# A change to a kernel

A Trainium2 kernel in raw Bass. Each change is traced through the code before it is run; then its result is given, and at the end why.

## The inputs

From the reference program:

~~~python
kernel_name = 'mk_vit_tower_postln_d1_tok_img768_r4_0dd60a'
~~~

The reference program's inputs, by name, type and shape:

~~~text
x: float32 [64, 224, 224, 3]
L0_tok_W: float32 [768, 192]
L0_tok_b: float32 [192]
L0_tok_class_token: float32 [192]
L0_tok_pos_emb: float32 [197, 192]
L0_attn_w_attn: float32 [192, 576]
L0_attn_b_attn: float32 [576]
L0_attn_w_proj: float32 [192, 192]
L0_attn_b_proj: float32 [192]
L0_ffn_Wg: float32 [192, 8]
L0_ffn_W1: float32 [8, 192, 1024]
L0_ffn_W2: float32 [8, 512, 192]
~~~

## The kernel

This version passes the check below. Parts that the changes do not touch are left out, as marked.

~~~python
from contextlib import ExitStack
import concourse.bass as bass
from concourse import mybir
F32 = mybir.dt.float32
F32R = mybir.dt.float32r
F16 = mybir.dt.float16
BF16 = mybir.dt.bfloat16
I32 = mybir.dt.int32
U32 = mybir.dt.uint32
ALU = mybir.AluOpType
ACT = mybir.ActivationFunctionType
AX = mybir.AxisListType
P = 128
B, T, C = 64, 197, 192
N = B * T
NH, HD = 12, 16
KT = 768 // P
C2 = C - P
NPAIR = B // 2
TI = T + 1
TP = 2 * TI
T1 = TI - P
STEPS = NH
NSTEP = NPAIR * STEPS
E, K2 = 8, 2
# ... lines 26 to 29 left out
NSLOT = E * K2 * SEG
# ... lines 31 to 34 left out
VW = HD + 1
HM = HID // P
WCOLS = 2 * 2 * HID + HM * C
NWORDS = 256
TRIES = 3
# ... lines 40 to 53 stand in the diff
    names = [n for _, _, n, _ in PIECES]
    upto = names.index(before) if before else len(names)
    return sum(1 for _, st, _, b in PIECES[:upto] if b == bank and st in stages)
def uses_before(i, bank):
    if isinstance(i, int):
        return sum(uses(bank, stages_of(n)) for n in range(i))
# ... lines 60 to 64 left out
        for par in range(2):
# ... lines 66 to 68 left out
def wait(eng, sem, value):
    if not (isinstance(value, int) and value <= 0):
        eng.wait_ge(sem, value)
class Words:
    def __init__(self, eng, words):
        self.eng, self.words, self.n = eng, words, 0
    def wait(self, *waits):
        for sem, value in waits:
            wait(self.eng, sem, value)
        self.n += 1
        w = self.words
        self.eng.tensor_tensor(w[:, self.n:self.n + 1], w[:, 0:1], w[:, 0:1], ALU.add)
def is_step(n):
    return not isinstance(n, int) or 0 <= n < NSTEP
class Banks:
    def __init__(self, i, stages, full, drained):
        self.i, self.stages, self.full, self.drained = i, stages, full, drained
        self.bank = {name: b for _, _, name, b in PIECES}
# ... lines 87 to 91 left out
    def wait_free(self, eng, name):
        wait(eng, self.drained[self.bank[name]], self.count(name))
    def wait_full(self, eng, name):
        wait(eng, self.full[self.bank[name]], self.count(name) + 1)
    def is_drained(self, name):
        return self.drained[self.bank[name]], self.count(name) + 1
    def wait_drained(self, eng, name):
        wait(eng, *self.is_drained(name))
class Chain:
    def __init__(self, eng, sem, base):
        self.eng, self.sem, self.base, self.n = eng, sem, base, 0
# ... lines 103 to 105 left out
    def sync(self):
        wait(self.eng, *self.last())
    def last(self):
        return self.sem, self.base + self.n
def repeat(ap, n):
    s = list(ap.shape)
    return ap.unsqueeze(1).broadcast_to([s[0], n] + s[1:])
def attention_block(nc, d):
    with ExitStack() as ctx:
        def sb(name, shape, dt):
            return ctx.enter_context(nc.sbuf_tensor(name, shape, dt))
        def sem(name):
            return ctx.enter_context(nc.semaphore(name))
        wtok_hi, wtok_lo = (sb(n, [P, KT, 2 * P], F32R) for n in ("wtok_hi", "wtok_lo"))
# ... lines 120 to 125 left out
        addend = sb("addend", [P, 2, TI], F32)
# ... lines 127 to 129 left out
        ident = sb("ident", [P, P], F32)
# ... lines 131 to 136 left out
        zeros = sb("zeros", [P, C], F32)
        word_v, word_p = sb("word_v", [1, NWORDS], F32), sb("word_p", [1, NWORDS], F32)
        x = [sb(f"x{n}", [P, KT, TP], F32) for n in range(2)]
        x_hi, x_lo = (sb(n, [P, KT, TP], F32R) for n in ("x_hi", "x_lo"))
        ht = [sb(f"ht{n}", [P, TP], F32) for n in range(2)]
        h0_hi, h0_lo, h1 = (sb(n, [P, TP], F32R) for n in ("h0_hi", "h0_lo", "h1"))
# ... lines 143 to 152 left out
        rmax = [sb(f"rmax{n}", [P, 2, 2], F32) for n in range(2)]
        maxrow = [sb(f"maxrow{n}", [2, TI], F32R) for n in range(2)]
        p32 = [sb(f"p32_{n}", [P, 2, TI + T1], F32) for n in range(2)]
        p_hi = [sb(f"p_hi{n}", [P, 2, TI + T1], F16) for n in range(2)]
        p_lo = [sb(f"p_lo{n}", [P, 2, TI + T1], F16) for n in range(2)]
# ... lines 158 to 165 left out
        xt0, xt1 = sb("xt0", [P, TP], F32), sb("xt1", [C2, TP], F32)
        logit, top = sb("logit", [P, 4, E], F32), sb("top", [P, 4, E], F32)
        topi = sb("topi", [P, 4, E], U32)
        idf, rank, over, sl = (sb(n, [P, 4, K2], F32) for n in ("idf", "rank", "over", "sl"))
        slot = [sb(f"slot{n}", [P, 4, K2], I32) for n in range(2)]
        oh = sb("oh", [P, 4, K2, E], F32)
        ohb, acc = sb("ohb", [P, 4, K2 * E], BF16), sb("acc", [P, 5, K2 * E], BF16)
        pos, po = sb("pos", [P, 4, K2 * E], F32), sb("po", [P, 4, K2 * E], F32)
        carry = sb("carry", [P, K2 * E], F32)
# ... lines 175 to 181 stand in the diff
        s_whi, s_set = sem("weights_hi"), sem("buffers_set")
        s_blank, s_clear = sem("blank_ready"), sem("dram_cleared")
        full = [sem("general0_full"), sem("general1_full")]
        drained = [sem("general0_drained"), sem("general1_drained")]
# ... lines 186 to 191 stand in the diff
        s_d2, s_d3 = sem("vector_step2"), sem("vector_step3")
        s_s, s_m = sem("scores_full"), sem("max_ready")
        s_mt, s_mrow = sem("max_turned"), sem("max_row_ready")
        s_st, s_exp = sem("turned_scores_full"), sem("exp_ready")
        s_mask, s_phi, s_plo = sem("p_masked"), sem("p_hi_ready"), sem("p_lo_ready")
        s_pv, s_pvt, s_y = sem("pv_full"), sem("pv_taken"), sem("y_ready")
# ... lines 198 to 203 left out
        loads = [(wg0, "wg0"), (wg1, "wg1"), (bqk, "bqk"),
                 (bvp, "bvp"), (postab, "pos"), (biastab, "bias"), (selb, "sel"),
                 (row2b, "row2"), (ident, "ident"), (masks, "masks"), (iota8, "iota8"),
                 (kbase, "kbase"), (valid, "valid"), (tid, "tid")]
# ... lines 208 to 214 stand in the diff
            part = [vs[par][:, :, :, c, 0:HD] for c in range(3)]
            return (part, vh[par][:, :, 0:C].rearrange("p t (h e) -> p t h e", e=HD),
                    vrest[:].rearrange("p t (h e) -> p t h e", e=HD))
        block = ctx.enter_context(nc.Block())
        @block.sync
        def _(sp):
            sp.dma_start(wtok, d["wtok"]).then_inc(s_w, 16)
            sp.dma_start(raw, d["raw"]).then_inc(s_w, 16)
            for dst, name in loads:
# ... lines 224 to 233 stand in the diff
                    for n, (im, hf, _, _) in enumerate(TILES):
                        sp.dma_start(d["x1"][bass.ds(p * (2 * T) + (im * T + hf * P), REAL[n]), :],
                                     pay[par][0:REAL[n], n, 2:2 + C]).then_inc(s_st1[par], 16)
# ... lines 237 to 242 stand in the diff
                             (acc, 0.0), (carry, 0.0), (zeros, 0.0), (p32[0], 0.0), (p32[1], 0.0),
                             (pay[0], 0.0), (pay[1], 0.0), (vs[0], 0.0), (vs[1], 0.0), (blank, 0.0),
                             (word_v, 0.0), (word_p, 0.0)):
                pool.memset(t[:], value).then_inc(s_set, 1)
# ... lines 247 to 252 left out
            def x_rest(p, q, k):
                pool.wait_ge(s_xhi, p * KT + (k + 1))
                pool.tensor_tensor(x_lo[:, k], x[q][:, k], x_hi[:, k].bitcast(F32), ALU.subtract)\
                    .then_inc(s_xlo, 1)
# ... lines 257 to 260 left out
            def body(i, turn, par, stages):
                for s in range(STEPS):
                    n = (i - 1) * STEPS + s - 2
                    if (2 in stages or s < 2) and is_step(n):
                        b = s % 2
                        words.wait((s_exp, n + 1))
# ... lines 267 to 275 left out
                    if s < 8 and 4 in stages:
                        p, o = i - 3, 1 - par
                        t, k = s // 2, s % 2
                        if s == 0:
                            words.wait((s_clear, 16 * NCLEAR), (s_slot, p + 1))
                        first = 2 if k == 0 else 0
                        pool.indirect_dma_start(
                            d["lists"][:, :],
                            bass.IndirectOffsetOnAxis(ap=slot[o][0:REAL[t], t, k:k + 1], axis=0),
                            pay[o][0:REAL[t], t, first:first + ROW], None,
                            bounds_check=NSLOT - 1, oob_is_err=False).then_inc(s_sc[o], 16)
# ... lines 287 to 293 stand in the diff
                    if s in XSTEPS and 1 in stages:
                        x_rest(i + 1, 1 - par, s - XSTEPS[0])
                if 1 in stages:
                    part, v3, r3 = v_parts(par)
                    pool.wait_ge(s_vhi, i * 2 + 1)
                    pool.tensor_tensor(r3, v3, part[0], ALU.subtract).then_inc(s_vstep, 1)
                    pool.wait_ge(s_vhi, i * 2 + 2)
                    pool.tensor_tensor(part[2], r3, part[1], ALU.subtract).then_inc(s_vsplit, 1)
            run_bodies(pool, body)
            for par in range(2):
                pool.wait_ge(s_sc[par], NPAIR // 2 * 8 * 16)
        @block.scalar
        def _(act):
            act.wait_ge(s_blank, 2)
            act.wait_ge(s_set, SETS)
            for e in range(E):
                for k in range(K2):
                    at = (e * K2 + k) * SEG
                    dst = d["lists"][at:at + SEG, :].rearrange("(p a t) c -> p a (t c)", p=P, t=TRIES)
                    src = blank[:, k].rearrange("p t c -> p (t c)")
                    act.dma_start(dst, repeat(src, SEG // P // TRIES)).then_inc(s_clear, 16)
# ... lines 315 to 318 left out
            act.activation(sel[:].rearrange("p a b -> p (a b)"), selb[:], ACT.Copy).then_inc(s_const, 1)
# ... lines 320 to 326 left out
            act.activation(wtok_hi[:], wtok, ACT.Copy).then_inc(s_whi, 1)
            def x_round(q, k):
                act.activation(x_hi[:, k], x[q][:, k], ACT.Copy).then_inc(s_xhi, 1)
            act.wait_ge(s_x[0], 16)
            for k in range(KT):
                x_round(0, k)
            def twice(dst, src):
                return act.activation(dst[:].rearrange("p t (a b) -> p t a b", a=2),
                                      src[:, :, P:C].unsqueeze(2).broadcast_to([P, 4, 2, C2]), ACT.Copy)
            def hi_pair(g, name, dst, sem_):
                g.wait_full(act, name)
                act.activation(dst, G[g.bank[name]][:, 0:TP], ACT.Copy).then_inc(sem_, 1)
            def body(i, turn, par, stages):
                g = body_at(i)
                for s in range(STEPS):
# ... lines 342 to 348 stand in the diff
                        act.wait_ge(s_st, n - 1)
                        wait(act, s_plo, n - 3)
# ... lines 351 to 363 stand in the diff
                        elif name[:2] == "QK":
                            t = int(name[2:])
                            g.wait_full(act, name)
                            act.activation(qk_hi[t][:], src[:, 0:TP], ACT.Identity,
                                           bias=bqk[:, t:t + 1]).then_inc(s_hi1, 1)
                        elif name[:2] == "SL" and int(name[2:]) % 2 == 0:
# ... lines 370 to 372 left out
                            act.activation(dst[par][:, 2 * (q // 4) + q % 2, :], src[:, 0:TP], ACT.Copy)\
                                .then_inc(drained[g.bank[name]], 1)
                        elif name == "TR0":
                            g.wait_full(act, name)
                            act.activation(xt0[:], src[:, 0:TP], ACT.Copy)\
                                .then_inc(drained[g.bank[name]], 1)
                        elif name == "TR1":
                            g.wait_full(act, name)
                            act.activation(xt1[:], src[0:C2, 0:TP], ACT.Copy)\
                                .then_inc(drained[g.bank[name]], 1)
                        elif name == "RT":
                            act.wait_ge(s_dif, i - 1)
                            act.activation(ex[:], dif[:], ACT.Exp).then_inc(s_ex, 1)
                    if s == 3 and 3 in stages:
                        act.wait_ge(s_y, (i - 1) * 2)
                        twice(y_twice, y32[par]).then_inc(s_ytwice, 1)
                    if (2 in stages or s < 2) and is_step(n - 2):
                        act.wait_ge(s_mask, n * 2 - 2)
                        wait(act, s_pv, n - 3)
                        act.activation(p_hi[s % 2][:], p32[s % 2][:], ACT.Copy).then_inc(s_phi, 1)
# ... lines 393 to 399 stand in the diff
                    part, v3, r3 = v_parts(par)
                    g.wait_drained(act, "V2")
                    g.wait_drained(act, "V3")
                    act.activation(part[0], v3, ACT.Copy).then_inc(s_vhi, 1)
                    act.wait_ge(s_vstep, i + 1)
                    act.activation(part[1], r3, ACT.Copy).then_inc(s_vhi, 1)
# ... lines 406 to 408 left out
        def _(pe):
# ... lines 410 to 412 left out
            def turned(g, name, src, first, width=P):
                g.wait_free(pe, name)
                b = g.bank[name]
                for t, (_, _, col, rows) in enumerate(TILES):
                    mm = pe.transpose(G[b][0:width, col:col + rows],
                                      src[0:rows, t, first:first + width], ident[0:rows, 0:rows])
                mm.then_inc(full[b], 1)
            def five(out, lhs, rhs):
# ... lines 421 to 426 stand in the diff
                for s in range(STEPS):
                    n = (i - 1) * STEPS + s
                    im, j = s // 6, s % 6
                    c0 = im * TI
                    if 2 in stages:
                        if s == 0:
                            body_at(i - 1).wait_drained(pe, "SL10")
                            body_at(i - 1).wait_drained(pe, "SL11")
                        wait(pe, s_m, n)
                        for hh in range(2):
                            hp = slice(64 * hh, 64 * hh + 64)
# ... lines 438 to 440 left out
                            pe.matmul(S[0:T1, hh, P:P + TI], qs[pb][hp, j, c0 + P:c0 + TI],
                                      ks[pb][hp, j, c0:c0 + TI], start=True, stop=False)
                            mm = pe.matmul(S[0:T1, hh, 2 * P:2 * P + T1], identb[0:T1, 0:T1],
                                           maskb[0:T1, 0:T1], start=False, stop=True)
                        mm.then_inc(s_s, 1)
                    if (2 in stages or s < 1) and is_step(n - 1):
# ... lines 447 to 454 stand in the diff
                        im2, j2 = s2 // 6, s2 % 6
                        cc, b2 = im2 * TI, (pb if s >= 2 else par)
                        row = maxrow[s % 2]
                        pe.wait_ge(s_mrow, n - 1)
                        wait(pe, s_exp, n - 2)
                        for hh in range(2):
                            hp = slice(64 * hh, 64 * hh + 64)
                            pe.matmul(ST[:, hh, 0:TI], ks[b2][hp, j2, cc:cc + P],
                                      qs[b2][hp, j2, cc:cc + TI], start=True, stop=False)
                            pe.matmul(ST[:, hh, 0:TI], row2[:, hh, :], row[:], start=False, stop=True)
                            pe.matmul(ST[0:T1, hh, TI:TI + T1], ks[b2][hp, j2, cc + P:cc + TI],
                                      qs[b2][hp, j2, cc + P:cc + TI], start=True, stop=False)
                            mm = pe.matmul(ST[0:T1, hh, TI:TI + T1], row2[:, hh, 0:T1],
                                           row[:, P:TI], start=False, stop=True)
# ... lines 469 to 487 stand in the diff
                            else:
                                pe.wait_ge(s_ytwice, i - 1)
                                turned(g, name, y_twice, 0)
                        elif name[:2] == "TR":
                            if name == "TR0":
                                pe.wait_ge(s_x1, i - 1)
                                turned(g, name, pay[par], 2)
                            else:
                                turned(g, name, pay[par], 2 + P, C2 + 2)
                        elif name[:2] == "QK":
                            t = int(name[2])
                            if t == 0:
                                pe.wait_ge(s_hlo, (i + 1) * 2)
                            g.wait_free(pe, name)
                            w = slice(t * P, (t + 1) * P)
                            five(G[b][:, 0:TP],
                                 [wa_hi[:, 0, w], wa_hi[:, 0, w], wa_lo[:, 0, w], wa_hi[:, 1, w],
                                  wa_lo[:, 1, w]],
                                 [h0_hi[:], h0_lo[:], h0_hi[:], h1[:], h1[:]]).then_inc(full[b], 1)
                        elif name[:2] == "SL":
# ... lines 508 to 511 left out
                            for part in range(2):
                                mm = pe.matmul(G[b][:, 0:TP], sel[:, 4 * which + 2 * jj + part, :],
                                               (qk_lo if part else qk_hi)[t][:],
                                               start=(part == 0), stop=(part == 1))
                            mm.then_inc(full[b], 1)
                        elif name[0] == "V":
# ... lines 518 to 526 left out
                            pe.matmul(out, h1[:, c], wa_hi[:, 1, w], start=False, stop=True)\
                                .then_inc(full[b], 1)
                        elif name[:2] == "PR":
                            if name == "PR0":
                                g.wait_drained(pe, "TY0")
                                g.wait_drained(pe, "TY1")
                            g.wait_free(pe, name)
                            for hf in range(2):
                                _, _, col, rows = TILES[2 * int(name[2]) + hf]
                                c = slice(col, col + rows)
                                mm = five(G[b][0:rows, hf * C:(hf + 1) * C],
# ... lines 538 to 540 left out
                            mm.then_inc(full[b], 1)
                        elif name == "LG":
                            g.wait_drained(pe, "TR0")
                            g.wait_drained(pe, "TR1")
                            g.wait_free(pe, name)
                            for t, (_, _, col, rows) in enumerate(TILES):
                                o = G[b][0:rows, t * E:(t + 1) * E]
                                pe.matmul(o, xt0[:, col:col + rows], wg0[:], start=True, stop=False)
                                mm = pe.matmul(o, xt1[:, col:col + rows], wg1[:], start=False, stop=True)
                            mm.then_inc(full[b], 1)
                        elif name == "RT":
                            pe.wait_ge(s_dif, i - 1)
                            g.wait_free(pe, name)
                            w = 4 * K2 * E
                            pe.matmul(G[b][:, 0:w], onesb, acc[:, 0:4].rearrange("p a b -> p (a b)"),
                                      start=True, stop=False)
                            pe.matmul(G[b][:, 0:w], lowb, ohb[:].rearrange("p a b -> p (a b)"),
# ... lines 558 to 568 stand in the diff
                        for hh in range(2):
                            hd = 2 * j3 + hh
                            v0 = vs[b3][:, 2 * im3, hd].rearrange("p a b -> p (a b)")
                            v1 = vs[b3][0:T1, 2 * im3 + 1, hd].rearrange("p a b -> p (a b)")
                            o0 = PV[:, hh * 3 * VW:(hh + 1) * 3 * VW]
                            o1 = PV[0:T1, P + hh * 3 * VW:P + (hh + 1) * 3 * VW]
                            pe.matmul(o0, p_hi[q][:, hh, 0:P], v0, start=True, stop=False)
                            pe.matmul(o0, p_lo[q][:, hh, 0:P], v0, start=False, stop=True)
                            pe.matmul(o1, p_hi[q][:, hh, P:TI], v0, start=True, stop=False)
                            pe.matmul(o1, p_lo[q][:, hh, P:TI], v0, start=False, stop=False)
                            pe.matmul(o1, p_hi[q][0:T1, hh, TI:TI + T1], v1, start=False, stop=False)
                            mm = pe.matmul(o1, p_lo[q][0:T1, hh, TI:TI + T1], v1, start=False, stop=True)
                        mm.then_inc(s_pv, 1)
            run_bodies(pe, body)
        @block.vector
        def _(dve):
            dve.wait_ge(s_w, 16 * (len(loads) + 2))
            dve.tensor_tensor(addend[:], postab[:], biastab[:], ALU.add).then_inc(s_const, 1)
# ... lines 587 to 589 left out
            dve.tensor_tensor(wa_lo[:].rearrange("p a b -> p (a b)"), raw[:, 0:a],
                              wa_hi[:].rearrange("p a b -> p (a b)").bitcast(F32), ALU.subtract)
            dve.tensor_tensor(wp_lo[:].rearrange("p a b -> p (a b)"), raw[:, a:],
                              wp_hi[:].rearrange("p a b -> p (a b)").bitcast(F32), ALU.subtract)\
                .then_inc(s_wsplit, 1)
            dve.wait_ge(s_vhset, 1)
            dve.wait_ge(s_set, SETS)
            dve.wait_ge(s_const, READY)
            words = Words(dve, word_v)
# ... lines 599 to 604 stand in the diff
                p = i - 2
                ch = Chain(dve, s_d3, p * D3)
                pb = pay[par]
                for s in range(STEPS):
                    n = (i - 1) * STEPS + s
                    if 2 in stages:
                        dve.wait_ge(s_s, n + 1)
                        wait(dve, s_mt, n - 1)
                        q = s % 2
                        dve.tensor_reduce(rmax[q][:, 0, :], S[:, :, 0:P], AX.X, ALU.max, negate=True)
                        dve.tensor_reduce(rmax[q][0:T1, 1, :], S[0:T1, :, P:P + TI], AX.X, ALU.max,
                                          negate=True).then_inc(s_m, 1)
# ... lines 617 to 632 stand in the diff
                            rest(src, hi, lo, every if k == 0 else upper).then_inc(drained[b], 1)
                        elif name[:2] == "QK":
                            t = int(name[2])
                            dve.wait_ge(s_hi1, i * 5 + (t + 3))
                            dve.scalar_tensor_tensor(
                                out=qk_lo[t][:], in0=src[:, 0:TP], scalar=bqk[:, t:t + 1],
                                in1=qk_hi[t][:].bitcast(F32), op0=ALU.add, op1=ALU.subtract)\
                                .then_inc(drained[b], 1)
                        elif name[:2] == "SL" and int(name[2:]) % 2 == 1:
# ... lines 642 to 644 left out
                            dve.tensor_copy(dst[par][:, 2 * (q // 4) + q % 2, :], src[:, 0:TP])\
                                .then_inc(drained[b], 1)
                        elif name[0] == "V":
                            g.wait_full(dve, name)
                            wait(dve, s_vsplit, i - 1)
                            t = int(name[1])
                            rows = TILES[t][3]
                            dve.tensor_tensor(vh[par][0:rows, t, :], src[0:rows, 0:2 * C],
                                              bvp[0:rows, :], ALU.add).then_inc(drained[b], 1)
                        elif name[:2] == "PR":
# ... lines 655 to 661 left out
                            ins.then_inc(drained[b], 1)
                            if name == "PR1":
                                g.wait_drained(dve, "PR0")
                                g.wait_drained(dve, "PR1")
# ... lines 666 to 668 left out
                                words.wait(ch.last())
# ... lines 670 to 675 left out
                        elif name == "LG":
# ... lines 677 to 680 left out
                            dve.tensor_copy(dst[0:T1, :, 1], lv[0:T1, :, 1]).then_inc(drained[b], 1)
                            words.wait(g.is_drained("LG"))
# ... lines 683 to 685 left out
                            words.wait(ch.last())
# ... lines 687 to 705 left out
                        elif name == "RT":
# ... lines 707 to 712 left out
                            dve.tensor_tensor(carry[:], src[:, w:w + K2 * E], carry[:], ALU.add)\
                                .then_inc(drained[b], 1)
# ... lines 715 to 726 left out
                            ch.mark(dve.tensor_tensor(slot[par][:], sl[:], over[:], ALU.add))
                            dve.wait_ge(s_ex, p + 1)
                            ch.mark(dve.tensor_scalar(den[:], ex[:], 1.0, None, ALU.add))
                            ch.sync()
                            ch.mark(dve.reciprocal(pb[:, :, C + 2], den[:]))
                            ch.mark(dve.tensor_copy(pb[:, :, C + 3], tid[:]))
                            ch.mark(dve.tensor_scalar(pb[:, :, 1], tid[:], float(N), None, ALU.add))
                            ch.sync()
                            ch.mark(dve.tensor_scalar(tid[:], tid[:], float(2 * T), None, ALU.add))
# ... lines 736 to 745 stand in the diff
                            dve.wait_ge(s_sc[par], (turn - 1) * 8 * 16)
                        dve.wait_ge(s_rstd, p + 1)
                        for t in range(4):
# ... lines 749 to 759 stand in the diff
                        dve.wait_ge(s_pv, n - 2)
                        if j3 == 0:
                            wait(dve, s_y, (i - 1 if s >= 3 else i - 2) * 2 + im3)
                        for hf, rows in ((0, P), (1, T1)):
                            v = PV[0:rows, hf * P:hf * P + 6 * VW]\
                                .rearrange("p (h c d) -> p h d c", h=2, c=3)
                            ins = dve.tensor_reduce(ys[0:rows, hf, 2 * j3:2 * j3 + 2, :], v, AX.X, ALU.add)
                        ins.then_inc(s_pvt, 1)
                        if j3 == 5:
                            y = y32[1 - par if s >= 3 else par]
                            dve.wait_ge(s_pvt, n - 2)
                            done = (i - 1 if s >= 3 else i - 2) * 2 + (im3 + 1)
                            dve.reciprocal(rden[:], ys[:, :, :, HD]).then_inc(s_d2, 1)
                            dve.wait_ge(s_d2, done)
                            for hf in range(2):
                                ins = dve.tensor_tensor(
                                    y[:, 2 * im3 + hf, :].rearrange("p (h e) -> p h e", e=HD),
# ... lines 777 to 782 stand in the diff
    NC2 = 2 * CPE
    W1C = 2 * 2 * HID
    with ExitStack() as ctx:
        def sb(name, shape, dt):
            return ctx.enter_context(nc.sbuf_tensor(name, shape, dt))
        def sem(name):
            return ctx.enter_context(nc.semaphore(name))
        ident = sb("e_ident", [P, P], F32)
# ... lines 791 to 797 left out
        wt = [sb(f"wt{n}", [P, 3], F32) for n in range(4)]
# ... lines 799 to 808 left out
        XT = [ctx.enter_context(nc.psum_tensor(f"XT{n}", [P, 512], F32)) for n in range(2)]
# ... lines 810 to 830 left out
        def parts(j, e):
            cols, to = weight_piece(j)
            src = raw[e][:, cols]
# ... lines 834 to 838 left out
        def _(sp):
            sp.dma_start(ident[:], d["ident"]).then_inc(s_id, 16)
            for e in range(2):
                sp.dma_start(raw[e][:], d["wexp"][e]).then_inc(s_raw[e], 16)
            chunk_rows = d["lists"].rearrange("(n p t) c -> n p t c", p=P, t=3)
            with sp.Fori(0, E // 2) as it:
                for cc in range(NC2):
                    if cc < 2:
                        sp.wait_ge(s_split, it * NC2 + cc if cc else it * NC2)
                    else:
                        sp.wait_ge(s_split, it * NC2 + (cc - 1))
                    sp.dma_start(rows[cc % 2][:], chunk_rows[it * NC2 + cc])\
                        .then_inc(s_rows[cc % 2], 16)
                    if cc % CPE == 2:
                        e = cc // CPE
                        sp.wait_ge(s_wlo, it * 20 + 10 * (e + 1))
                        sp.dma_start(raw[e][:], d["wexp"][it * 2 + (e + 2)]).then_inc(s_raw[e], 16)
        @block.gpsimd
        def _(pool):
# ... lines 858 to 861 left out
            for j in range(10):
                src, hi, _ = parts(j, 0)
                pool.tensor_copy(hi, src).then_inc(s_whi, 1)
            def scatter(it, cc, t):
                n = 3 * cc + t
                words.wait((s_yout, it * (3 * NC2) + (n + 1)))
# ... lines 868 to 872 left out
            def columns_twice(it, cc):
                q, (x0, _, _) = cc % 2, layout(cc)
                words.wait((s_rows[q], it * (NC2 // 2 * 16) + 16 * (cc // 2 + 1)),
# ... lines 876 to 879 left out
            with pool.Fori(0, E // 2) as it:
                columns_twice(it, 0)
                for cc in range(NC2):
# ... lines 883 to 887 left out
                    words.wait((s_ug, it * (4 * NC2) + 4 * cc))
                    src, hi, _ = parts(j, e)
                    pool.tensor_copy(hi, src).then_inc(s_whi, 1)
# ... lines 891 to 895 left out
            for q in range(6):
                pool.wait_ge(s_out[q], 16 * (E // 2) * (NC2 // 2))
        @block.tensor
        def _(pe):
            pe.wait_ge(s_id, 16)
            def turn_rows(it, cc):
# ... lines 902 to 906 left out
                for t in range(3):
                    mm = pe.transpose(XT[1][:, t * P:(t + 1) * P], twice[cc % 2][:, t, :], ident[:])
                mm.then_inc(s_xt, 1)
            def first(it, cc, m):
# ... lines 911 to 919 left out
                for bank, c in ((GT[m % 2], HID + m * P), (UP[m % 2], m * P)):
                    w = slice(c, c + P)
                    for k, (a, b) in enumerate(((w1_hi[e][:, 0, w], x0_hi[q]), (w1_hi[e][:, 0, w], x0_lo[q]),
                                                (w1_lo[e][:, 0, w], x0_hi[q]), (w1_hi[e][:, 1, w], x1[q]),
                                                (w1_lo[e][:, 1, w], x1[q]))):
                        mm = pe.matmul(bank[:, 0:TILE3], a, b[:], start=(k == 0), stop=(k == 4))
                mm.then_inc(s_ug, 1)
            def second(it, cc, t):
# ... lines 928 to 936 left out
                for m in range(HM):
# ... lines 938 to 944 left out
                    if m == HM - 1:
                        mm = wide()
                mm.then_inc(s_y, 1)
# ... lines 948 to 959 left out
        def _(act):
            def rows_hi(it, cc):
                act.wait_ge(s_xt, it * NC2 + (cc + 1))
                act.activation(x0_hi[cc % 2][:], XT[0][:, 0:TILE3], ACT.Copy).then_inc(s_xhi, 1)
                act.activation(x1[cc % 2][:], XT[1][:, 0:TILE3], ACT.Copy).then_inc(s_xhi, 1)
            def y_lo(it, cc, t):
                n = 3 * cc + t
                act.wait_ge(s_y, it * (3 * NC2) + (n + 1))
                act.activation(ylo[n % 2][:], Y[n % 2][:, C:2 * C], ACT.Copy,
                               scale=wt[cc % 4][:, t:t + 1]).then_inc(s_ylo, 1)
            def hidden_hi(it, cc, m):
                act.wait_ge(s_a, it * (4 * NC2) + (4 * cc + m + 1))
                act.activation(a_hi[cc % 2][:, m], a32[m % 2][:], ACT.Copy).then_inc(s_ahi, 1)
# ... lines 973 to 988 left out
        def _(dve):
            def split_piece(k, j, e):
                dve.wait_ge(s_whi, k)
                src, hi, lo = parts(j, e)
                dve.tensor_tensor(lo, src, hi.bitcast(F32), ALU.subtract).then_inc(s_wlo, 1)
            for j in range(10):
                split_piece(j + 1, j, 0)
            def rows_lo(it, cc):
# ... lines 997 to 1008 left out
                dve.tensor_tensor(x1[q][C2:P, :], XT[1][C2:P, 0:TILE3], x1[q][C2:P, :].bitcast(F32),
                                  ALU.subtract).then_inc(s_split, 1)
            def y_out(it, cc, t):
# ... lines 1012 to 1015 left out
                dve.scalar_tensor_tensor(out=yout[q][:], in0=Y[n % 2][:, 0:C], scalar=wt[cc % 4][:, t:t + 1],
                                         in1=ylo[n % 2][:], op0=ALU.mult, op1=ALU.add).then_inc(s_yout, 1)
            def hidden_lo(it, cc, m):
                dve.wait_ge(s_ahi, it * (4 * NC2) + (4 * cc + m + 1))
                dve.tensor_tensor(a_lo[cc % 2][:, m], a32[m % 2][:], a_hi[cc % 2][:, m].bitcast(F32),
                                  ALU.subtract).then_inc(s_alo, 1)
# ... lines 1022 to 1039 left out
def last_block(nc, d, out):
# ... lines 1041 to 1044 left out
    RT = 5
    RP = REST // RT
    assert RP * RT == REST and RP <= P
    with ExitStack() as ctx:
        def sb(name, shape, dt):
            return ctx.enter_context(nc.sbuf_tensor(name, shape, dt))
        def sem(name):
            return ctx.enter_context(nc.semaphore(name))
# ... lines 1053 to 1080 left out
        def _(sp):
            def body(c, turn, q, rows, t):
                wait(sp, s_o, c - (NB - 1))
                for dst, v, ap, f in ((a, x_v, d["x1"], 0), (y0, y0_v, d["y"], 0), (y1, y1_v, d["y"], N)):
                    src = v[c] if rows == P else rest(ap, f)
                    sp.dma_start(dst[q][0:rows, 0:t, :], src).then_inc(s_in[q], 16)
            chunks(sp, body)
        @block.gpsimd
        def _(pool):
# ... lines 1090 to 1092 left out
            def power(c, q, rows, t):
                pool.wait_ge(s_var, c + 1)
                wait(pool, s_o, c - (NB - 1))
                pool.tensor_tensor(rstd[q][0:rows, 0:t], var[q][0:rows, 0:t], half[0:rows, 0:t],
                                   ALU.pow).then_inc(s_rstd, 1)
            def body(c, turn, q, rows, t):
                pool.wait_ge(s_in[q], (turn + 1) * 48)
                pool.tensor_tensor(a[q][0:rows, 0:t], a[q][0:rows, 0:t], y0[q][0:rows, 0:t],
                                   ALU.add).then_inc(s_sum, 1)
# ... lines 1102 to 1106 left out
        def _(dve):
# ... lines 1108 to 1114 left out
            def body(c, turn, q, rows, t):
                dve.wait_ge(s_sum, c + 1)
                dve.tensor_tensor(a[q][0:rows, 0:t], a[q][0:rows, 0:t], y1[q][0:rows, 0:t],
                                  ALU.add).then_inc(s_all, 1)
# ... lines 1119 to 1124 left out
                words.wait((s_stat, c + 1), (s_o, c - (NB - 1)))
# ... lines 1126 to 1134 left out
        def _(act):
            def body(c, turn, q, rows, t):
                wait(act, s_st[q], turn * 16)
# ... lines 1138 to 1156 left out
def kernel(x, L0_tok_W, L0_tok_b, L0_tok_class_token, L0_tok_pos_emb, L0_attn_w_attn,
           L0_attn_b_attn, L0_attn_w_proj, L0_attn_b_proj, L0_ffn_Wg, L0_ffn_W1, L0_ffn_W2):
    import ml_dtypes
    import numpy as np
    import concourse.bacc as bacc
    from concourse.bass_utils import run_bass_kernel_spmd
    f32, bf16 = np.float32, ml_dtypes.bfloat16
# ... lines 1164 to 1172 stand in the diff
        return np.stack([w[:P], np.concatenate([w[P:], w[P:]])], axis=1)
    heads = np.arange(C).reshape(3, 64)
    order = np.concatenate([np.concatenate([g, C + g]) for g in heads] + [2 * C + np.arange(C)])
    wa, ba = np.asarray(L0_attn_w_attn)[:, order], np.asarray(L0_attn_b_attn)[order]
    wp, bp = np.asarray(L0_attn_w_proj), np.asarray(L0_attn_b_proj)
    wa = np.concatenate([wa, np.eye(C, dtype=f32)], axis=1)
    ins["raw"] = np.concatenate([feature_tiles(wa).reshape(P, -1), feature_tiles(wp).reshape(P, -1)], axis=1)
    ins["bqk"] = ba[:2 * C].reshape(3, P).T
    ins["bvp"] = np.broadcast_to(np.concatenate([ba[2 * C:], bp]), (P, 2 * C))
    def image_columns(t):
        full = np.zeros((C, TI), f32)
# ... lines 1184 to 1196 left out
    for jj in range(2):
        for hh in range(2):
            for r in range(4):
                for e in range(HD):
                    src, dst = HD * (2 * jj + hh) + e, 64 * hh + HD * r + e
# ... lines 1202 to 1225 left out
~~~

## The check

Each version is built for the chip and then run in the instruction-level simulator with its race detector on. The run must end, and the outputs must be finite and agree with the reference within bounds. A version can fail by a data race, a semaphore race, a deadlock, NaN or inf, wrong values, a read of memory that it has not written, or a refusal by the build. The simulator fills memory that was never written with NaN and refuses most reads of bytes that still belong to an earlier tile. The race detector takes semaphore waits and drains, with what follows from them, as order. Queue order serves between TensorE's matmuls and transposes, except in the row-tile case below; on another engine it does not order a compute instruction's write after an earlier compute instruction's read, whatever the distance. It also counts as data races, when nothing orders them, two engines on one PSUM bank and 32-partition quadrant, reads included; two matmuls from different row tiles of one tiling mode into one bank and quadrant; and two Pool instructions in which different Q7 cores both read or both write the same 16 partitions, the cores being counted from each operand's start partition. A wait on an engine's compute instruction covers its earlier compute instructions. Most reads of SBUF or PSUM bytes last written under another tensor's name are refused, padding included.

## Change 1, to the kernel above

~~~diff
--- before.py
+++ after.py
@@ -40,14 +40,14 @@
 TILES = [(im, hf, im * TI + hf * P, T1 if hf else P) for im in range(2) for hf in range(2)]
 REAL = [T - P if hf else P for _, hf, _, _ in TILES]
 PIECES = [
-    (0, 1, "E0", 0), (1, 1, "E1", 1),
-    (3, 1, "QK0", 0), (3, 1, "QK1", 1), (4, 3, "TY0", 0), (4, 3, "TY1", 1),
-    (4, 1, "QK2", 0), (5, 3, "PR0", 1), (5, 1, "SL0", 0), (5, 1, "SL1", 1), (6, 3, "PR1", 0),
-    (6, 1, "SL2", 1), (6, 1, "SL3", 0), (7, 1, "SL4", 1), (7, 1, "SL5", 0), (7, 1, "V0", 1),
-    (8, 3, "TR0", 0), (8, 3, "TR1", 1), (8, 1, "SL6", 0), (8, 1, "SL7", 1),
-    (9, 3, "LG", 0), (9, 1, "SL8", 1), (9, 1, "V1", 0), (10, 1, "SL9", 1), (10, 1, "SL10", 0),
-    (10, 1, "V2", 1), (11, 3, "RT", 0), (11, 1, "SL11", 1), (11, 1, "V3", 0),
+    (1, 1, "QK0", 0), (2, 1, "QK1", 1), (2, 1, "QK2", 0), (3, 1, "SL0", 1), (3, 1, "SL1", 0),
+    (4, 3, "TY0", 1), (4, 3, "TY1", 0), (4, 1, "SL2", 1), (4, 1, "SL3", 0), (5, 3, "PR0", 1),
+    (5, 1, "SL4", 0), (6, 3, "PR1", 1), (6, 1, "SL5", 0), (7, 1, "V0", 1), (7, 1, "SL6", 0),
+    (8, 3, "TR0", 1), (8, 3, "TR1", 0), (8, 1, "SL7", 1), (9, 3, "LG", 0), (9, 1, "SL8", 1),
+    (9, 1, "V1", 0), (10, 1, "SL9", 1), (10, 1, "SL10", 0), (10, 1, "V2", 1), (11, 3, "RT", 0),
+    (11, 1, "SL11", 1), (11, 1, "V3", 0),
 ]
+EMBED = {5: (0, 0), 6: (0, 2), 7: (0, 4), 9: (1, 0), 10: (1, 2), 11: (1, 4)}
 def stages_of(i):
     return tuple(k for k in (1, 2, 3, 4) if 0 <= i - (k - 1) < NPAIR)
 def uses(bank, stages, before=None):
@@ -175,7 +175,8 @@
         dif, ex, den = (sb(n, [P, 4], F32) for n in ("dif", "ex", "den"))
         G = [ctx.enter_context(nc.psum_tensor(f"G{n}", [P, 512], F32)) for n in range(2)]
         PV = ctx.enter_context(nc.psum_tensor("PV", [P, 512], F32))
-        MT = ctx.enter_context(nc.psum_tensor("MT", [P, 512], F32))
+        MT = PV[0:2, 2 * P:2 * P + TI]
+        EB = ctx.enter_context(nc.psum_tensor("EB", [P, 512], F32))
         S = ctx.enter_context(nc.psum_tensor("S", [P, 2, 512], F32))
         ST = ctx.enter_context(nc.psum_tensor("ST", [P, 2, 512], F32))
         s_w, s_const = sem("weights_loaded"), sem("constants_ready")
@@ -186,6 +187,7 @@
         s_x = [sem("x0_loaded"), sem("x1_loaded")]
         s_hi1, s_hi3 = sem("hi_part1"), sem("hi_part3")
         s_ytwice = sem("y_columns_twice")
+        s_ef, s_ed = sem("embedded"), sem("embedding_drained")
         s_xhi, s_xlo, s_hlo = sem("x_hi_part"), sem("x_split"), sem("h_split")
         s_vstep, s_vsplit = sem("v_rest"), sem("v_split")
         s_vhi = sem("v_rounded")
@@ -208,7 +210,7 @@
         SETS = 17
         NCLEAR = E * K2 + 1
         READY = 5
-        XSTEPS = range(4, 4 + KT)
+        XSTEPS = range(KT)
         def body_at(i):
             return Banks(i, stages_of(i) if isinstance(i, int) else (1, 2, 3, 4), full, drained)
         def v_parts(par):
@@ -224,10 +226,11 @@
                 sp.dma_start(dst[:], d[name]).then_inc(s_w, 16)
             sp.dma_start(x[0][:], d["xt"][0]).then_inc(s_x[0], 16)
             sp.wait_ge(s_wsplit, 1)
+            sp.dma_start(x[1][:], d["xt"][1]).then_inc(s_x[1], 16)
             def body(i, turn, par, stages):
                 if 1 in stages:
-                    wait(sp, s_xlo, i * KT)
-                    sp.dma_start(x[1 - par][:], d["xt"][i + 1]).then_inc(s_x[1 - par], 16)
+                    sp.wait_ge(s_xlo, (i + 1) * KT)
+                    sp.dma_start(x[par][:], d["xt"][i + 2]).then_inc(s_x[par], 16)
                 if 3 in stages:
                     p = i - 2
                     sp.wait_ge(s_x1, p + 1)
@@ -237,6 +240,7 @@
             run_bodies(sp, body)
             for par in range(2):
                 sp.wait_ge(s_st1[par], NPAIR // 2 * 4 * 16)
+                sp.wait_ge(s_x[par], (NPAIR // 2 + 1) * 16)
         @block.gpsimd
         def _(pool):
             for t, value in ((vh[0], 0.0), (logit, 0.0), (r, 0.0), (ys, 1.0), (half, -0.5),
@@ -287,7 +291,7 @@
                     if s == 7 and 3 in stages:
                         pool.wait_ge(s_var, i - 1)
                         pool.tensor_tensor(rstd[:], rstd[:], half[:], ALU.pow).then_inc(s_rstd, 1)
-                    if s == 1 and 1 in stages:
+                    if s == 0 and 1 in stages:
                         pool.wait_ge(s_hi1, i * 5 + 1)
                         pool.tensor_tensor(h0_lo[:], ht[0][:], h0_hi[:].bitcast(F32), ALU.subtract)\
                             .then_inc(s_hlo, 1)
@@ -342,7 +346,7 @@
                     n = (i - 1) * STEPS + s
                     if (2 in stages or s < 1) and is_step(n - 1):
                         act.wait_ge(s_mt, n)
-                        act.activation(maxrow[(s - 1) % 2][:], MT[0:2, 0:TI], ACT.Copy)\
+                        act.activation(maxrow[(s - 1) % 2][:], MT[:, 0:TI], ACT.Copy)\
                             .then_inc(s_mrow, 1)
                     if (2 in stages or s < 2) and is_step(n - 2):
                         b = s % 2
@@ -351,13 +355,13 @@
                         act.activation(p32[b][:, :, 0:TI], ST[:, :, 0:TI], ACT.Exp, scale=SCALE)
                         act.activation(p32[b][0:T1, :, TI:TI + T1], ST[0:T1, :, TI:TI + T1],
                                        ACT.Exp, scale=SCALE).then_inc(s_exp, 1)
+                    if s == 0 and 1 in stages:
+                        for k in range(2):
+                            act.wait_ge(s_ed, i * 2 + (k + 1))
+                            act.activation((h0_hi, h1)[k][:], ht[k][:], ACT.Copy).then_inc(s_hi1, 1)
                     for name in g.pieces(s):
                         src = G[g.bank[name]]
-                        if name[0] == "E":
-                            g.wait_drained(act, name)
-                            k = int(name[1])
-                            act.activation((h0_hi, h1)[k][:], ht[k][:], ACT.Copy).then_inc(s_hi1, 1)
-                        elif name == "TY0":
+                        if name == "TY0":
                             hi_pair(g, name, y0_hi[:], s_hi3)
                         elif name == "TY1":
                             hi_pair(g, name, y1[:], s_hi3)
@@ -393,7 +397,7 @@
                     if s in XSTEPS and 1 in stages:
                         k = s - XSTEPS[0]
                         if k == 0:
-                            g.wait_full(act, "E1")
+                            act.wait_ge(s_ef, (i + 1) * 2)
                             act.wait_ge(s_x[1 - par], (turn + 1 + par) * 16)
                         x_round(1 - par, k)
                 if 1 in stages:
@@ -421,6 +425,21 @@
                 for n in range(5):
                     mm = pe.matmul(out, lhs[n], rhs[n], start=(n == 0), stop=(n == 4))
                 return mm
+            def embed(p, ft, k0):
+                if ft == 0:
+                    pe.wait_ge(s_xlo, p * KT + (k0 + 2))
+                if k0 == 0:
+                    wait(pe, s_ed, p * 2 + ft)
+                w = slice(ft * P, (ft + 1) * P)
+                for k in (k0, k0 + 1):
+                    for c, (wt, xp) in enumerate(((wtok_hi, x_hi), (wtok_lo, x_hi), (wtok_hi, x_lo))):
+                        mm = pe.matmul(EB[:, 0:TP], wt[:, k, w], xp[:, k],
+                                       start=(k == 0 and c == 0), stop=(k == KT - 1 and c == 2))
+                if k0 == KT - 2:
+                    mm.then_inc(s_ef, 1)
+            for ft in range(2):
+                for k0 in range(0, KT, 2):
+                    embed(0, ft, k0)
             def body(i, turn, par, stages):
                 g = body_at(i)
                 pb = 1 - par
@@ -447,8 +466,9 @@
                         q = (s - 1) % 2
                         pe.wait_ge(s_m, n)
                         wait(pe, s_mrow, n - 1)
-                        pe.transpose(MT[0:2, 0:P], rmax[q][:, 0, :], ident[:])
-                        pe.transpose(MT[0:2, P:TI], rmax[q][0:T1, 1, :], ident[0:T1, 0:T1])\
+                        wait(pe, s_pvt, n - 3)
+                        pe.transpose(MT[:, 0:P], rmax[q][:, 0, :], ident[:])
+                        pe.transpose(MT[:, P:TI], rmax[q][0:T1, 1, :], ident[0:T1, 0:T1])\
                             .then_inc(s_mt, 1)
                     if (2 in stages or s < 2) and is_step(n - 2):
                         s2 = (s - 2) % STEPS
@@ -469,19 +489,7 @@
                         mm.then_inc(s_st, 1)
                     for name in g.pieces(s):
                         b = g.bank[name]
-                        if name[0] == "E":
-                            if name == "E0":
-                                pe.wait_ge(s_xlo, (i + 1) * KT)
-                            g.wait_free(pe, name)
-                            w = slice(int(name[1]) * P, (int(name[1]) + 1) * P)
-                            for k in range(KT):
-                                for c, (wt, xp) in enumerate(((wtok_hi, x_hi), (wtok_lo, x_hi),
-                                                              (wtok_hi, x_lo))):
-                                    mm = pe.matmul(G[b][:, 0:TP], wt[:, k, w], xp[:, k],
-                                                   start=(k == 0 and c == 0),
-                                                   stop=(k == KT - 1 and c == 2))
-                            mm.then_inc(full[b], 1)
-                        elif name[:2] == "TY":
+                        if name[:2] == "TY":
                             if name == "TY0":
                                 pe.wait_ge(s_y, (i - 1) * 2)
                                 turned(g, name, y32[par], 0)
@@ -558,11 +566,14 @@
                                       start=False, stop=True)
                             pe.matmul(G[b][:, w:w + K2 * E], onesb, acc[:, 4], start=True, stop=True)\
                                 .then_inc(full[b], 1)
+                    if 1 in stages and s in EMBED:
+                        embed(i + 1, *EMBED[s])
                     if (2 in stages or s < 3) and is_step(n - 3):
                         s3 = (s - 3) % STEPS
                         im3, j3 = s3 // 6, s3 % 6
                         b3, q = (pb if s >= 3 else par), (s - 3) % 2
                         pe.wait_ge(s_plo, n - 2)
+                        pe.wait_ge(s_mrow, min(n, NSTEP) if isinstance(n, int) else n)
                         wait(pe, s_pvt, n - 3)
                         if s3 == 0:
                             pe.wait_ge(s_vsplit, i - (0 if s >= 3 else 1))
@@ -599,6 +610,16 @@
             D3 = 23
             def rest(src, hi, lo, rows):
                 return dve.tensor_tensor(lo[rows], src[rows, 0:TP], hi[rows].bitcast(F32), ALU.subtract)
+            def embedded(p, k):
+                dve.wait_ge(s_ef, p * 2 + (k + 1))
+                wait(dve, s_hlo, p * 2)
+                dve.scalar_tensor_tensor(
+                    out=ht[k][:].rearrange("p (a b) -> p a b", a=2),
+                    in0=EB[:, 0:TP].rearrange("p (a b) -> p a b", a=2),
+                    scalar=1.0 / 255.0, in1=repeat(addend[:, k], 2),
+                    op0=ALU.mult, op1=ALU.add).then_inc(s_ed, 1)
+            embedded(0, 0)
+            embedded(0, 1)
             def body(i, turn, par, stages):
                 g = body_at(i)
                 every, upper = slice(0, P), slice(C2, P)
@@ -617,16 +638,7 @@
                     for name in g.pieces(s):
                         b = g.bank[name]
                         src = G[b]
-                        if name[0] == "E":
-                            g.wait_full(dve, name)
-                            k = int(name[1])
-                            wait(dve, s_hlo, i * 2)
-                            dve.scalar_tensor_tensor(
-                                out=ht[k][:].rearrange("p (a b) -> p a b", a=2),
-                                in0=src[:, 0:TP].rearrange("p (a b) -> p a b", a=2),
-                                scalar=1.0 / 255.0, in1=repeat(addend[:, k], 2),
-                                op0=ALU.mult, op1=ALU.add).then_inc(drained[b], 1)
-                        elif name[:2] == "TY":
+                        if name[:2] == "TY":
                             k = int(name[2])
                             dve.wait_ge(s_hi3, p * 2 + (k + 1))
                             hi, lo = (y0_hi, y0_lo) if k == 0 else (y1, y1)
@@ -736,10 +748,12 @@
                             dve.tensor_tensor(pb[:, :, 0], ex[:], pb[:, :, C + 2], ALU.mult)\
                                 .then_inc(s_slot, 1)
                             assert ch.n == D3, ch.n
-                    if s == 2 and 1 in stages:
+                    if s == 0 and 1 in stages:
                         dve.wait_ge(s_hi1, i * 5 + 2)
                         dve.tensor_tensor(h1[C2:P], ht[1][C2:P], h1[C2:P].bitcast(F32), ALU.subtract)\
                             .then_inc(s_hlo, 1)
+                    if s == 8 and 1 in stages:
+                        embedded(i + 1, 0)
                     if s == 7 and 3 in stages:
                         if not isinstance(i, int) or p >= 2:
                             dve.wait_ge(s_st1[par], (turn - 1) * 4 * 16)
@@ -749,11 +763,6 @@
                             ins = dve.tensor_scalar(pb[:, t, 2:2 + C], r[:, t, :], mv[:, t, 0:1],
                                                     rstd[:, t:t + 1], ALU.subtract, ALU.mult)
                         ins.then_inc(s_x1, 1)
-                    if (2 in stages or s < 2) and is_step(n - 2):
-                        q = s % 2
-                        dve.wait_ge(s_phi, n - 1)
-                        dve.tensor_tensor(p_lo[q][:], p32[q][:], p_hi[q][:], ALU.subtract)\
-                            .then_inc(s_plo, 1)
                     if (2 in stages or s < 3) and is_step(n - 3):
                         s3 = (s - 3) % STEPS
                         im3, j3 = s3 // 6, s3 % 6
@@ -777,6 +786,13 @@
                                     ys[:, hf, :, 0:HD],
                                     rden[:, hf].unsqueeze(2).broadcast_to([P, NH, HD]), ALU.mult)
                             ins.then_inc(s_y, 1)
+                    if (2 in stages or s < 2) and is_step(n - 2):
+                        q = s % 2
+                        dve.wait_ge(s_phi, n - 1)
+                        dve.tensor_tensor(p_lo[q][:], p32[q][:], p_hi[q][:], ALU.subtract)\
+                            .then_inc(s_plo, 1)
+                if 1 in stages:
+                    embedded(i + 1, 1)
             run_bodies(dve, body)
 def expert_block(nc, d):
     CPE = K2 * SEG // TILE3
@@ -1164,9 +1180,9 @@
     ins = {}
     px = np.asarray(x).reshape(B, 14, 16, 14, 16, 3).transpose(2, 4, 5, 0, 1, 3)
     px = px.reshape(KT, P, NPAIR, 2, T - 1)
-    xt = np.zeros((NPAIR + 1, P, KT, 2, TI), f32)
+    xt = np.zeros((NPAIR + 2, P, KT, 2, TI), f32)
     xt[:NPAIR, ..., 1:T] = px.transpose(2, 1, 0, 3, 4)
-    ins["xt"] = xt.reshape(NPAIR + 1, P, KT, TP)
+    ins["xt"] = xt.reshape(NPAIR + 2, P, KT, TP)
     twice = np.concatenate([np.arange(C), np.arange(P, C)])
     ins["wtok"] = np.asarray(L0_tok_W)[:, twice].reshape(KT, P, 2 * P).transpose(1, 0, 2)
     def feature_tiles(w):
~~~

### Trace

1. The diff in order.
 - PIECES loses E0 and E1 and is reordered over banks 0 and 1; an EMBED table is added.
 - MT becomes columns 256..453 of PV. EB is a new PSUM tensor. s_ef and s_ed are new. XSTEPS moves to 0..5.
 - SP preloads x[1], then loads pair i+2 into x[par]; final s_x waits are added.
 - Pool's h0_lo moves to step 0.
 - ACT's h0_hi and h1 are now both at step 0, on s_ed; x_round waits on s_ef.
 - PE gains embed(), new waits around MT and PV, and a prelude.
 - DVE gains embedded(), h1 moves to step 0, and p_lo moves after the PV reduction.
 - xt gains one pair of zeros.

2. PSUM space: G takes 2 banks, PV 1, EB 1, S 2 and ST 2, which is 8 of 8. MT ends at column 2*128+198 = 454. PV data ends at 128+2*51 = 230. Nothing overlaps.

3. MT and PV share one bank, and three engines touch it. Can two meet there?
 - At step n PE transposes n-1 after `wait(pe, s_pvt, n - 3)`. The last PV write was for n-4, so count n-3 means that DVE has finished reading it.
 - ACT reads MT after `s_mt, n`. PE's PV matmuls for n-3 wait `s_mrow` for n, so ACT has finished.
 - DVE reads PV after `s_pv, n - 2`, hence after that ACT read. At n=50 the chain is s_pvt 47, s_mt 50, s_mrow 50, s_pv 48.
 - Tail, i=33: n=384, 385, 386 wait on min(n,384)=384, and s_mrow ends at 384. The last transpose (383, at n=384) waits for s_pvt 381, which step 383 supplies.
 The chain closes on both sides.

4. Do the transposes in PV's bank spoil accumulation? The Trainium skill's PSUM page says that first_mm clears bits over bank × quadrant, not data. Every PV group runs start to stop within one PE step, with no transpose between. The row positions in that bank all start at partition 0 (K=128 or 70), so no row tile pair arises.

5. EB. embed(p,0) at k0=0 waits for s_ed ≥ 2p, and embed(p,1) for 2p+1. DVE's `embedded` waits for s_ef 2p+k+1 and then increments s_ed.
 - Prelude: PE reaches s_ef 1, DVE s_ed 1, PE s_ef 2, DVE s_ed 2.
 - Body 0: ft 0 at steps 5, 6, 7 waits for s_ed 2; s_ef becomes 3. DVE at step 8 takes s_ed to 3. ft 1 at step 9 needs 3. After the loop DVE makes it 4.
 - Body 31 embeds pair 32, all zeros, and s_ed ends at 66.
 start is set only at k=0, c=0, and nothing else uses that bank, so the pauses between steps do no harm. Its operands are legal: one PSUM input, plus addend in SBUF. addend is written earlier in DVE's prelude, ahead of the s_const wait.

6. The x buffers. Body i loads pair i+2 into x[par] after s_xlo ≥ 6(i+1), so pair i has been read by Pool, and by ACT through s_xhi.
 - ACT waits for (turn+1+par)*16 on x[1-par]. Body 0: x[1] count 1, pair 1. Body 1: x[0] count 2, pair 2. Body 30: turn 15, 16 counts, pair 31. Body 31: 17 counts, pair 32.
 - Can two loads be in flight on one semaphore? The next load into that buffer follows s_xlo, which follows ACT's wait for the previous one. No.
 - Body 31 loads index 33, and xt has 34 entries. Both final waits are 17*16, matching 17 loads each.

7. x_hi and x_lo are rewritten at steps 0..5. ACT first waits for s_ef ≥ 2(i+1), so embed(i) is complete; Pool follows through s_xhi. embed(i+1,0,k0) waits for s_xlo 6(i+1)+k0+2, and ft 1 follows in PE order. Every operand is written before use.

8. h0_hi is now written after s_ed ≥ 2i+1, which DVE posts at step 8 of body i-1, while V1 to V3 of that body still have to read h0 and h1. Does ACT overwrite early? At the end of body i-1 ACT runs `g.wait_drained(act, "V2")` and `g.wait_drained(act, "V3")`; those drains follow PE's matmuls. ACT's step 0 comes after them on its own queue. Pool's h0_lo and DVE's h1 follow through s_hi1. The removed E waits are thereby replaced.

9. ht is overwritten by embedded(i+1,·) after s_hlo ≥ 2(i+1). That takes both Pool's h0_lo and DVE's h1 of body i, each of which waited on the ACT read through s_hi1. The next increments of s_hlo require the new s_ed, so the count cannot be met by the wrong ones.

10. PIECES. All 27 names remain, with no duplicate.
 - SL0 is on bank 1, behind QK1. If the left-out SL lines hold no wait, is qk 0 ready? wait_free covers DVE's drain of QK1, and with it the earlier QK0 split on DVE.
 - SL4 on bank 0 comes after QK2 and SL1, and qk 1 is covered too.
 - qs[par] is read by ST at steps 0 and 1 of body i. SL0 fills at step 3 behind those in PE order, and its consumers wait on full.
 - PR0 and PR1 now both use bank 1. PR1 waits for PR0 to drain, and DVE's `wait_drained` of each has distinct counts.

11. Cyclic waits.
 - Step 0: DVE reduces n, then h1 waits for ACT, which waits for PE's transposes and ST; these need s_m n and s_pvt n-3, both already produced. PE's QK0 at step 1 needs s_hlo, given at step 0.
 - Step 4: TY0 needs s_y 2(i-1), which DVE gives at step 2. TY1 needs ACT's `twice` at step 3.
 - Step 8: TR0 needs s_x1 from DVE step 7; DVE's embedded needs PE step 7 and the s_hlo counts of step 0.
 - Step 11: RT, SL11, V3, then embed, then PV; DVE takes them in the same order, and its last embedded comes after the PV work.
 No engine waits on one that stands behind it.

12. p_lo after the PV reduction: PE's PV for n-3 needs s_plo n-2, given in DVE's step n-1, so no cycle. p_lo[q] was last read by PV n-4; s_phi n-1 follows ACT's wait for s_pv n-3, which covers it.

13. Weighing. No fault shows in the printed lines. The riskiest access is MT inside PV's bank, closed by `wait(pe, s_pvt, n - 3)` before the transposes and by the s_mrow wait before the PV matmuls. Next is h0_hi, closed by ACT's V2 and V3 waits. The left-out SL and prelude lines leave a small remainder. The forecast is that the version passes.

Verdict before the run: it passes the check (chance of passing: 87 in 100).

### Result

The version passed the check.

## Why change 1 passed

A near version failed with a data race:

~~~text
PsumBankConflict: PSUM bank conflict (core 0): PE WRITE(PV) and the earlier Activation READ(PV) both use PSUM bank 2, partitions 0-31, and nothing orders them: the earlier instruction is Activation instruction #61 and engine PE is only synchronized with Activation instructions through #59.
Prior Instruction I-1013 : ACT Activation wait:S[max_turned]>=3 out=[dt.float32r@maxrow0_set:[[198, 2], [1, 198]]] in=[dt.float32@PV_set+256:[[512, 2], [1, 198]], 0, 1, 0] func=ActivationFunctionType.Copy  update:S[max_row_ready]++1
[cut]
~~~

From that version to this one:

~~~diff
--- before.py
+++ after.py
@@ -467,4 +467,5 @@
                         pe.wait_ge(s_m, n)
                         wait(pe, s_mrow, n - 1)
+                        wait(pe, s_pvt, n - 3)
                         pe.transpose(MT[:, 0:P], rmax[q][:, 0, :], ident[:])
                         pe.transpose(MT[:, P:TI], rmax[q][0:T1, 1, :], ident[0:T1, 0:T1])\
@@ -573,4 +574,5 @@
                         b3, q = (pb if s >= 3 else par), (s - 3) % 2
                         pe.wait_ge(s_plo, n - 2)
+                        pe.wait_ge(s_mrow, min(n, NSTEP) if isinstance(n, int) else n)
                         wait(pe, s_pvt, n - 3)
                         if s3 == 0:
@@ -762,9 +764,4 @@
                                                     rstd[:, t:t + 1], ALU.subtract, ALU.mult)
                         ins.then_inc(s_x1, 1)
-                    if (2 in stages or s < 2) and is_step(n - 2):
-                        q = s % 2
-                        dve.wait_ge(s_phi, n - 1)
-                        dve.tensor_tensor(p_lo[q][:], p32[q][:], p_hi[q][:], ALU.subtract)\
-                            .then_inc(s_plo, 1)
                     if (2 in stages or s < 3) and is_step(n - 3):
                         s3 = (s - 3) % STEPS
@@ -790,4 +787,9 @@
                                     rden[:, hf].unsqueeze(2).broadcast_to([P, NH, HD]), ALU.mult)
                             ins.then_inc(s_y, 1)
+                    if (2 in stages or s < 2) and is_step(n - 2):
+                        q = s % 2
+                        dve.wait_ge(s_phi, n - 1)
+                        dve.tensor_tensor(p_lo[q][:], p32[q][:], p_hi[q][:], ALU.subtract)\
+                            .then_inc(s_plo, 1)
                 if 1 in stages:
                     embedded(i + 1, 1)
~~~

The easiest place to break is `MT = PV[0:2, 2 * P:2 * P + TI]`. The columns do not overlap (256..453 against at most 229), but the check's rule counts two engines on one PSUM bank and quadrant as a race. MT lies on partitions 0-1, in the message's quadrant 0-31.

At step n ACT reads MT after `s_mt` reaches n, while PE goes on to the PV matmuls for n-3. Of the waits in the PV block, only `pe.wait_ge(s_mrow, min(n, NSTEP) if isinstance(n, int) else n)` makes PE wait for that read.

The near version lacked it. The message's read waits for max_turned ≥ 3 and writes maxrow0, which is n=3. PE's transposes there waited only for `s_mrow` 2. The pair is therefore likely ACT's read at n=3 and PE's PV matmuls for step 0; the message does not give the PE instruction. The new wait asks for 3.

The opposite side is DVE's PV reduction against the next transposes. At step n-1 DVE posts `s_m` before it reduces PV for n-4, so `pe.wait_ge(s_m, n)` does not cover the reduction. `wait(pe, s_pvt, n - 3)` does. A version lacking only that line was not run.

The PSUM page says such a collision raises PSUM_COLLISION on trn2, with wrong data likely for the reader.

The trace in hindsight. The forecast was right. Step 3 decided it: it closed the shared bank with the two waits that the near version lacked, and its numbers recount (at n=50: 47, 50, 50, 48; in the tail `s_mrow` ends at 384, and `s_pvt` 381 comes from DVE's step 383).



Step 10 rested on left-out SL lines, and said so by its condition; the pass settles that doubt for the simulator. The pass also bears out, for the simulator, the absence of a cycle in step 11 and the reuse of h0_hi in step 8. It settles nothing about the chip.

To carry over. When a PSUM tensor is folded into another's bank, check each pair of engines on that bank and quadrant in both directions, even where the columns are disjoint: here ACT's read of MT before PE's PV write, and DVE's read of PV before PE's transpose.
